# A change to a kernel

A Trainium2 kernel in raw Bass. Each change is traced through the code before it is run; then its result is given, and at the end why.

## The inputs

From the reference program:

~~~python
kernel_name = 'mk_adaln_d1_jaxref_r8_4a8789'
_drawn_inputs = setup_inputs
def setup_inputs(seed: int=0):
    np.random.seed(seed)
    _w = jnp.asarray
    def _L0_attn_setup():
        import jax, jax.numpy as jnp
        import numpy as np
        N_HEAD = 16
        key = jax.random.key(seed)
        k1, k2, k3 = jax.random.split(key, 3)
        B, T, C = (4, 256, 256)
        x = jax.random.normal(k1, (B, T, C), dtype=jnp.float32)
        w_attn = jax.random.normal(k2, (C, 3 * C), dtype=jnp.float32) * (1.0 / np.sqrt(C))
        b_attn = jnp.zeros((3 * C,), dtype=jnp.float32)
        w_proj = jax.random.normal(k3, (C, C), dtype=jnp.float32) * (1.0 / np.sqrt(C))
        b_proj = jnp.zeros((C,), dtype=jnp.float32)
        return {'x': x, 'w_attn': w_attn, 'b_attn': b_attn, 'w_proj': w_proj, 'b_proj': b_proj}
    _L0_attn_in = _L0_attn_setup()
    def _L0_ffn_setup():
        import jax, jax.numpy as jnp
        import numpy as np
        GROUP_SIZE = 64
        def ternary_quant(w_fp32, g=GROUP_SIZE):
            w = w_fp32.astype(jnp.bfloat16)
            w_g = w.reshape(-1, g)
            scale = jnp.clip(jnp.mean(jnp.abs(w_g), axis=-1, keepdims=True), 1e-08, None)
            q = jnp.clip(jnp.round(w_g / scale), -1, 1)
            w_hat = (q * scale).reshape(w.shape)
            return w + jax.lax.stop_gradient(w_hat - w)
        def rms_norm(x):
            eps = jnp.finfo(x.dtype).eps.astype(jnp.float32)
            xf = x.astype(jnp.float32)
            inv = jax.lax.rsqrt(jnp.mean(xf * xf, axis=-1, keepdims=True) + eps)
            return (xf * inv).astype(x.dtype)
        key = jax.random.key(seed)
        k1, k2, k3 = jax.random.split(key, 3)
        B, S, D = (2, 256, 256)
        H = 4 * D
        x = jax.random.normal(k1, (B, S, D), dtype=jnp.float32).astype(jnp.bfloat16)
        w_gate_up = jax.random.normal(k2, (2 * H, D), dtype=jnp.float32) * 0.02
        w_proj = jax.random.normal(k3, (D, H), dtype=jnp.float32) * 0.02
        return {'x': x, 'w_gate_up': w_gate_up, 'w_proj': w_proj}
    _L0_ffn_in = _L0_ffn_setup()
    _L0_c = _w((lambda *s: np.random.randn(*s).astype(np.float32) * 0.05)(4, 256))
    _L0_wmod = _w((lambda *s: np.random.randn(*s).astype(np.float32) * 0.05)(256, 6 * 256) * 256 ** (-0.5))
    _d = {'L0_attn_x': _L0_attn_in['x'], 'L0_attn_w_attn': _L0_attn_in['w_attn'], 'L0_attn_b_attn': _L0_attn_in['b_attn'], 'L0_attn_w_proj': _L0_attn_in['w_proj'], 'L0_attn_b_proj': _L0_attn_in['b_proj'], 'L0_ffn_w_gate_up': _L0_ffn_in['w_gate_up'], 'L0_ffn_w_proj': _L0_ffn_in['w_proj'], 'L0_c': _L0_c, 'L0_wmod': _L0_wmod}
    _x0 = _d['L0_attn_x']
    _d['L0_attn_x'] = jax.random.normal(jax.random.fold_in(jax.random.key(seed), 1), (4, 256, 256), dtype=_x0.dtype)
    del _x0
    return _d
def setup_inputs(seed=0):
    import zlib
    import numpy as np
    out = dict(_drawn_inputs(seed))
    spreads = {'L0_attn_b_attn': (0.0, 0.293), 'L0_attn_b_proj': (0.0, 0.303)}
    factors = {}
    for name, (base, spread) in spreads.items():
        noise = np.random.default_rng([zlib.crc32(name.encode()), seed]).standard_normal(out[name].shape)
        drawn = base * np.exp(spread * noise) if base else spread * noise
        out[name] = jnp.asarray(drawn.astype(out[name].dtype))
    for name, factor in factors.items():
        out[name] = (out[name] * factor).astype(out[name].dtype)
    return out
~~~

## The kernel

This version passes the check below. Parts that the changes do not touch are left out, as marked.

~~~python
from contextlib import ExitStack
import concourse.bass as bass
from concourse import mybir
F32 = mybir.dt.float32
F32R = mybir.dt.float32r
BF16 = mybir.dt.bfloat16
U16 = mybir.dt.uint16
ALU = mybir.AluOpType
ACT = mybir.ActivationFunctionType
AX = mybir.AxisListType
P = 128
BANK = 512
H = 16
# ... lines 14 to 19 left out
NU = H // 2
NRING = 3
NX = 2
QCH = 3
def plan(B, HT):
# ... lines 25 to 50 stand in the diff
        steps += [gu[0], ("pv", i, 1)]
        if ok(i + 2):
            steps.append(("v", i + 2))
        steps.append(gu[1])
        if ok(i + 1):
# ... lines 56 to 62 stand in the diff
    steps += [("gu", B - 1, u) for u in range(HT // 2)] + [("down", B - 1), ("ss", B - 1)]
    return [s for s in steps if s]
def number(steps, kinds):
    return {s: n for n, s in enumerate(s for s in steps if s[0] in kinds)}
def adaln_block(nc, x, w_attn, b_attn, w_proj, b_proj, w_gate_up, w_down, c, wmod, out):
    B, T, C = x.shape
    D = C // H
    CT = C // P
    QB = T // P
    HID = w_down.shape[1]
    HT = HID // P
    GT = 2 * HT
    GU = HT // 2
# ... lines 76 to 78 left out
    KX = KS + SHIFT_PARTS
    NQ = GT * C + CT * HID
    QW = NQ // QCH
# ... lines 82 to 89 stand in the diff
            return ctx.enter_context(nc.sbuf_tensor(name, shape, dt))
        def sem(name):
            return ctx.enter_context(nc.semaphore(name))
        xs = sb("xs", [P, B, QB, C])
        c_sb = sb("c_sb", [B, C])
        wat = sb("wat", [P, CT, 3 * C])
        wpr = sb("wpr", [P, CT, C])
        bqk_rows = sb("bqk_rows", [2, C])
        bqk_by_channel = sb("bqk_by_channel", [2, C])
        bqk = sb("bqk", [P, CT, 2])
        bv = sb("bv", [P, C])
        bpr = sb("bpr", [P, C])
        wguT = sb("wguT", [P, CT, 2 * HID], F32R)
        wdnT = sb("wdnT", [P, HT, C], F32R)
# ... lines 104 to 108 left out
        ident = sb("ident", [P, P])
        ident16 = sb("ident16", [P, P], BF16)
        maskq = sb("maskq", [P, 2, P], BF16)
# ... lines 112 to 118 stand in the diff
        gate = sb("gate", [P, B, 2, C])
        bnst = sb("bnst", [P, QB, 6])
        stat = sb("stat", [P, QB, 2])
# ... lines 122 to 125 left out
        qk32 = sb("qk32", [P, 2 * CT, T])
        qkp = sb("qkp", [P, 3, 2 * CT, T], BF16)
# ... lines 128 to 137 left out
        x1 = [sb(f"x1_{i}", [P, QB, C]) for i in range(2)]
# ... lines 139 to 153 left out
        hb = sb("hb", [P, HT, T])
        hsq = sb("hsq", [P, HT, T])
        hp = sb("hp", [P, 2, HT, T], F32R)
        h2p = sb("h2p", [P, 2, CT, T], F32R)
        qst.append(sb("qst1", [KX, H, T], BF16))
# ... lines 159 to 166 stand in the diff
        const_zero, const_ready, vz_zero, ones_ready = (
            sem(n) for n in ("const_zero", "const_ready", "vz_zero", "ones_ready"))
        ring_full, bank_full = sem("ring_full"), sem("bank_full")
        ring_free = [sem(f"ring_free{i}") for i in range(NRING)]
        bank_free = [sem(f"bank_free{i}") for i in range(NX)]
        csil_ready, grow_ready = sem("csil_ready"), sem("grow_ready")
        wb_ready, wmask_ready, wsign_ready, wmag_ready, what_ready, wq_ready = (
            sem(n) for n in ("wb_ready", "wmask_ready", "wsign_ready", "wmag_ready", "what_ready", "wq_ready"))
        dve_step, pool_step = sem("dve_step"), sem("pool_step")
        var_ready, rstd_ready, xn_ready = sem("var_ready"), sem("rstd_ready"), sem("xn_ready")
        qkhi_ready, wmin_ready, sum_ready = sem("qkhi_ready"), sem("wmin_ready"), sem("sum_ready")
        part_ready, parts_out, stack_in, shift_ready, shift_in = (
            sem(n) for n in ("part_ready", "parts_out", "stack_in", "shift_ready", "shift_in"))
        xn2_var, rstd2_ready, xr_ready, x1_ready, xn2_ready, h2lo_ready = (
            sem(n) for n in ("xn2_var", "rstd2_ready", "xr_ready", "x1_ready", "xn2_ready", "h2lo_ready"))
        silu_ready, hhi_ready, hlo_ready, sq_ready, rinv_ready, out_ready, out_sent = (
            sem(n) for n in ("silu_ready", "hhi_ready", "hlo_ready", "sq_ready", "rinv_ready",
                             "out_ready", "out_sent"))
        def ring(*step):
            return U[RING[step] % NRING]
        def bank(*step):
            return X[BANKS[step] % NX]
        def frees(*step):
            if step in RING:
                return ring_free[RING[step] % NRING]
            return bank_free[BANKS[step] % NX]
        def filled(eng, *step):
            if step in RING:
                eng.wait_ge(ring_full, RING[step] + 1)
            else:
                eng.wait_ge(bank_full, BANKS[step] + 1)
        def read(eng, *step):
            if step in RING:
                eng.wait_ge(frees(*step), RING[step] // NRING + 1)
            else:
                eng.wait_ge(frees(*step), BANKS[step] // NX + 1)
# ... lines 203 to 223 stand in the diff
                sp.wait_ge(parts_out, 16 * 3 * (b + 1))
# ... lines 225 to 231 stand in the diff
                    sp.dma_start(qst[b % 2][rows, :, :],
                                 scratch[b % 2, 0:n, 0].rearrange("i (d h) n -> i d (h n)", h=H)).then_inc(stack_in, 16)
                    sp.dma_start(kst[b % 2][rows, :, :],
                                 scratch[b % 2, top:top + 1, 1].rearrange("i (d h) n -> i d (h n)", h=H)
                                 .to_broadcast([n, D, H * T])).then_inc(stack_in, 16)
                    row += n * D
            def send_shift(b):
                read(sp, "maxT", b)
                for i in range(SHIFT_PARTS):
                    sp.dma_start(qst[b % 2][KS + i:KS + i + 1, :, :], mparts[:, i, :]).then_inc(shift_in, 16)
# ... lines 242 to 250 stand in the diff
                    write_parts(i + 2)
                if i >= 2:
# ... lines 253 to 257 left out
            for b in range(B - 2, B):
                send_out(b)
# ... lines 260 to 266 stand in the diff
            for m in (ident, ident16):
                nc.gpsimd.affine_select(out=m[:, :], in_=m[:, :], compare_op=ALU.not_equal, fill=1.0, base=0,
                                        pattern=[[-1, P]], channel_multiplier=1).then_inc(const_ready, 1)
            nc.gpsimd.affine_select(out=maskq[:, :, :], in_=maskq[:, :, :], compare_op=ALU.is_ge, fill=MASKED, base=0,
# ... lines 271 to 291 stand in the diff
                pool.wait_ge(pool_step, b + 1)
                for q in range(QB):
                    nc.gpsimd.tensor_tensor(xr[:, q, :], xs[:, b, q, :], gbp[:, :], ALU.add).then_inc(xr_ready, 1)
            def scaled(i):
                mask = wmask[:, i * QW:(i + 1) * QW].rearrange("p (g n) -> p g n", n=GROUP)
                pool.wait_ge(wmask_ready, i + 1)
                nc.gpsimd.tensor_tensor(mask, mask, wscale[:, i * QG:(i + 1) * QG].unsqueeze(2).to_broadcast([P, QG, GROUP]),
                                        ALU.mult).then_inc(wmag_ready, 1)
            def hidden_low(b, u):
                n = GU * b + u
                pool.wait_ge(hhi_ready, n + 1)
                nc.gpsimd.tensor_tensor(hp[:, 1, 2 * u:2 * u + 2, :], hb[:, 2 * u:2 * u + 2, :],
                                        hp[:, 0, 2 * u:2 * u + 2, :].bitcast(F32), ALU.subtract).then_inc(hlo_ready, 1)
            def less_weights(i):
                cols = slice(i * QW, (i + 1) * QW)
                pool.wait_ge(what_ready, i + 1)
                nc.gpsimd.tensor_tensor(wmask[:, cols], wmask[:, cols], wb[:, cols], ALU.subtract)\
                    .then_inc(wmin_ready, 1)
            def square_sum(b, u):
                n = GU * b + u
                pool.wait_ge(sq_ready, n + 1)
                if u >= 2:
                    pool.wait_ge(sum_ready, GU * b + u - 1)
                if u >= 1:
                    nc.gpsimd.tensor_tensor(hsq[:, 0:2, :], hsq[:, 0:2, :], hsq[:, 2 * u:2 * u + 2, :],
                                            ALU.add).then_inc(sum_ready, 1)
                if u == GU - 1:
                    pool.wait_ge(sum_ready, GU * b + u)
                    nc.gpsimd.tensor_tensor(hsq[:, 0, :], hsq[:, 0, :], hsq[:, 1, :], ALU.add).then_inc(sum_ready, 1)
# ... lines 321 to 325 left out
            def rsqrt2(b):
                rsqrt(xn2_var, b + 1, rstd, vareps, rstd2_ready)
# ... lines 328 to 334 left out
            pool.wait_ge(rstd_ready, 2)
            pool.wait_ge(vz_zero, 2)
            nc.gpsimd.memset(kst[1][KS:KX, :, :], 1.0).then_inc(ones_ready, 1)
            pool.wait_ge(ones_ready, 2)
# ... lines 339 to 346 stand in the diff
                    rsqrt1(i + 3)
                residual(i)
                if i == 0:
# ... lines 350 to 383 stand in the diff
                nc.scalar.activation(dst.rearrange("p (d h) -> p d h", h=H), src.rearrange("p (h d) -> p d h", d=D),
                                     ACT.Copy).then_inc(done, 1)
            act.wait_ge(bqk_in, 16)
            by_channel(bqk_by_channel[:, :], bqk_rows[:, :], bqk_ordered)
            act.wait_ge(wqk_in, 16)
# ... lines 389 to 398 left out
            def modulated1(b):
                if b == 0:
                    read(act, "modc", 0)
                else:
                    filled(act, "v", b - 1)
                modulated("trA", b, 2, 0, (hT,))
            def modulated2(b):
# ... lines 406 to 408 left out
                modulated("tr2", b, 6, 4, (h2, h2p[:, 0, :, :]))
            def qk(b):
                filled(act, "qk", b)
# ... lines 412 to 428 stand in the diff
                    filled(act, "pv", b - 1, u // (NU // CT))
                nc.scalar.activation(probs[:, u, :], ring("st", b, u)[:, :, :].rearrange("p a n -> p (a n)")[:, 0:UW],
                                     ACT.Exp, scale=SCALE).then_inc(frees("st", b, u), 1)
# ... lines 432 to 448 left out
            def weight_signs(i):
                cols = slice(i * QW, (i + 1) * QW)
                act.wait_ge(wb_ready, i + 1)
                nc.scalar.activation(wsign[:, cols], wb[:, cols], ACT.Sign).then_inc(wsign_ready, 1)
            def weights(n):
# ... lines 454 to 461 left out
                nc.scalar.activation(dst, src, ACT.Copy).then_inc(frees("wT", n), 1)
            modulated1(0)
            qk(0)
            modulated1(1)
# ... lines 466 to 485 stand in the diff
                        weights(2 * u - 1)
# ... lines 487 to 492 stand in the diff
                        silu(i - 1, u)
                        hidden_high(i - 1, u - 1)
# ... lines 495 to 505 left out
        def _(dve):
            steps = [0]
            def link(*instructions):
                for ins in instructions:
# ... lines 510 to 519 stand in the diff
                                            ALU.subtract, ALU.mult).then_inc(done, 1)
            def csil_columns():
                filled(dve, "modT")
                nc.vector.tensor_copy(bqk[:, :, :], bank("modT")[:, CT * B:CT * B + 2 * CT].rearrange("p (t s) -> p t s", s=2))
                nc.vector.tensor_copy(csT[:, :, :], bank("modT")[:, 0:CT * B].rearrange("p (t b) -> p t b", b=B))\
# ... lines 525 to 531 left out
            def gates():
                filled(dve, "grow")
                raw = bank("grow")[0:B, :]
                sgn, mag, res = grow[:, 0, :], grow[:, 1, :], grow[:, 2, :]
                link(nc.vector.tensor_scalar(sgn, raw, 0.0, 2.0, ALU.is_ge, ALU.mult))
                nc.vector.scalar_tensor_tensor(mag, sgn, -1.0, raw, ALU.add, ALU.mult).then_inc(frees("grow"), 1)
                read(dve, "grow")
                link(nc.vector.tensor_scalar_max(mag, mag, 0.25))
                nc.vector.scalar_tensor_tensor(res, sgn, -1.0, mag, ALU.add, ALU.mult).then_inc(grow_ready, 1)
# ... lines 541 to 551 left out
            def threshold(i):
                mag = wmask[:, i * QW:(i + 1) * QW].rearrange("p (g n) -> p g n", n=GROUP)
                thr = wthr[:, i * QG:(i + 1) * QG]
                nc.vector.tensor_tensor(mag, mag, thr.unsqueeze(2).to_broadcast([P, QG, GROUP]),
                                        ALU.is_gt).then_inc(wmask_ready, 1)
            def signed(i):
                w = wmask[:, i * QW:(i + 1) * QW]
                dve.wait_ge(wsign_ready, i + 1)
                dve.wait_ge(wmag_ready, i + 1)
                nc.vector.tensor_tensor(w, w, wsign[:, i * QW:(i + 1) * QW], ALU.mult).then_inc(what_ready, 1)
            def plus_weights(i):
                w = wmask[:, i * QW:(i + 1) * QW]
                dve.wait_ge(wmin_ready, i + 1)
                nc.vector.tensor_tensor(w, w, wb[:, i * QW:(i + 1) * QW], ALU.add).then_inc(wq_ready, 1)
            def layernorm1(b):
                dve.wait_ge(x_in[b], 16)
                if b >= 1:
# ... lines 569 to 579 stand in the diff
                    filled(dve, "pv", b - 2, CT - 1)
                for kb in range(QB):
                    dst = vz[b % 2][:, kb, :, :].rearrange("p (j a) n -> p j (a n)", a=2)
                    src = bank("v", b)[:, kb * C:(kb + 1) * C].rearrange("p (j a n) -> p j a n", a=2, n=D)
                    bias = bv[:, :].rearrange("p (j a n) -> p j a n", a=2, n=D)
                    for a in range(2):
                        last = nc.vector.tensor_tensor(dst[:, :, 48 * a:48 * a + D], src[:, :, a, :], bias[:, :, a, :],
                                                       ALU.add)
# ... lines 588 to 603 stand in the diff
                    filled(dve, "maxT", b - 1)
                r = ring("m", b, u)
# ... lines 606 to 616 left out
                nc.vector.tensor_tensor(mparts[:, 1, :], m, mparts[:, 0, :], ALU.subtract).then_inc(frees("maxT", b), 1)
            def y(b, t):
                filled(dve, "pv", b, t)
                if b >= 1 and t == 0:
                    filled(dve, "wo", b - 1)
                link(nc.vector.reciprocal(rden[:, :], bank("pv", b, t)[:, T:2 * T]))
                nc.vector.tensor_tensor(yT[:, t, :], bank("pv", b, t)[:, 0:T], rden[:, :], ALU.mult)\
# ... lines 624 to 629 stand in the diff
                last.then_inc(frees("wo", b), 1)
# ... lines 631 to 644 stand in the diff
                    dve.wait_ge(sq_ready, GU * (b - 1) + u + 1)
                    dve.wait_ge(hlo_ready, GU * (b - 1) + u + 1)
                nc.vector.tensor_tensor(hb[:, 2 * u:2 * u + 2, :].rearrange("p a n -> p (a n)"), sg[:, u % 2, :],
                                        ring("gu", b, u)[:, 1, :], ALU.mult).then_inc(frees("gu", b, u), 1)
            def mean_square(b):
                filled(dve, "ss", b)
                nc.vector.tensor_scalar(ms[:, :], bank("ss", b)[:, 0:QB], 1.0 / HID, RMS_EPS, ALU.mult, ALU.add)\
# ... lines 652 to 655 left out
                last = [nc.vector.scalar_tensor_tensor(att[:, q, :], bank("down", b)[:, q * C:(q + 1) * C],
                                                       rinv[:, q:q + 1], gate[:, b, 1, :], ALU.mult, ALU.mult)
                        for q in range(QB)][-1]
# ... lines 659 to 673 left out
            for n in range(3):
                part(1, n)
            values(1)
            for u in range(NU):
                maxima(0, u)
            shifts(0)
            magnitudes(0)
# ... lines 681 to 698 stand in the diff
                        signed(0)
# ... lines 700 to 720 stand in the diff
                    hidden(i - 1, 1)
# ... lines 722 to 748 stand in the diff
                    nc.tensor.transpose(bank("modT")[:, t * B:(t + 1) * B], c_sb[:, t * P:(t + 1) * P], ident[0:B, 0:B])
                for t in range(CT):
                    last = nc.tensor.transpose(bank("modT")[:, CT * B + 2 * t:CT * B + 2 * t + 2], bqk_by_channel[:, t * P:(t + 1) * P],
# ... lines 752 to 766 left out
            def gate_rows():
                pe.wait_ge(gates_in, 16)
                for n, j in enumerate((2, 5)):
                    for k in range(CT):
# ... lines 771 to 779 stand in the diff
                    for q in range(QB):
                        last = nc.tensor.transpose(bank(step, b)[:, t * T + q * P:t * T + (q + 1) * P],
# ... lines 782 to 793 left out
            def v(b):
                if b == 0:
                    pe.wait_ge(wv_in, 16)
                for q in range(QB):
                    for k in range(CT):
                        last = mm(bank("v", b)[:, q * C:(q + 1) * C], hT[:, k, q * P:(q + 1) * P], wat[:, k, 2 * C:3 * C],
                                  start=(k == 0), stop=(k == CT - 1))
                return last
            def scores(b, u):
                q_, k_, r = qst[b % 2], kst[b % 2], ring("m", b, u)
                pe.wait_ge(stack_in, 16 * 6 * (b + 1))
                for a in range(2):
                    h = 2 * u + a
                    mm(r[:, 0, a * T:(a + 1) * T], q_[0:KS, h, P:T], k_[0:KS, h, :], start=(a == 0), stop=False)
                mm(r[:, 0, :].rearrange("p (a n) -> p a n", n=T)[:, :, P:T], ident16[:, :], maskq[:, :, :],
                   start=False, stop=True)
# ... lines 810 to 817 left out
                    last = nc.tensor.transpose(bank("maxT", b)[0:H, q * P:(q + 1) * P], nmax[:, q, :], ident[:, :])
# ... lines 819 to 861 left out
            def gate_up(b, u):
# ... lines 863 to 872 left out
                return last
            def down(b):
# ... lines 875 to 892 stand in the diff
                    if n < 8:
                        g, t = divmod(n, CT)
                        src = (4 * g + i) * C + t * P
                        pe.wait_ge(wq_ready, 1 if g < 2 else 2)
                    else:
                        src = GT * C + (i % 2) * HID + (2 * (n - 8) + i // 2) * P
                        pe.wait_ge(wq_ready, QCH)
# ... lines 900 to 906 stand in the diff
            for step in STEPS:
                if step in RING:
# ... lines 909 to 917 left out
def kernel(**inputs):
# ... lines 919 to 924 left out
    for name in INS:
        a = np.ascontiguousarray(inputs[name])
        arrays[f"in_{name}"] = a
        args.append(nc.dram_tensor(f"in_{name}", a.shape, mb.dt.from_np(a.dtype), kind="ExternalInput").ap())
    shape = arrays["in_L0_attn_x"].shape
    args.append(nc.dram_tensor("out_x", shape, mb.dt.float32, kind="ExternalOutput").ap())
# ... lines 931 to 933 left out
~~~

## The check

Each version is built for the chip and then run in the instruction-level simulator with its race detector on. The run must end, and the outputs must be finite and agree with the reference within bounds. A version can fail by a data race, a semaphore race, a deadlock, NaN or inf, wrong values, a read of memory that it has not written, or a refusal by the build. The simulator fills memory that was never written with NaN and refuses most reads of bytes that still belong to an earlier tile.

## Change 1, to the kernel above

~~~diff
--- before.py
+++ after.py
@@ -25,26 +25,21 @@
     ok = lambda b: 0 <= b < B
     steps = [("modT",), ("trA", 0), ("modc", 0), ("qk", 0), ("v", 0), ("trA", 1), ("qk", 1), ("grow",), ("modc", 1),
              ("v", 1)]
-    for u in range(NU):
-        steps.append(("m", 0, u))
-        if u < B:
-            steps.append(("gate", u))
-    steps += [("maxT", 0), ("trA", 2), ("qk", 2)]
+    steps += [("m", 0, u) for u in range(NU)] + [("maxT", 0), ("trA", 2), ("qk", 2)]
     for i in range(B):
-        if i >= 1 and ok(i + 2):
-            steps.append(("trA", i + 2))
+        last = i == B - 1
         for u in range(NU):
             steps.append(("st", i, u))
             if ok(i + 1):
                 steps.append(("m", i + 1, u))
             if u == 0 and i >= 1 and ok(i + 2):
                 steps.append(("qk", i + 2))
-            if u == 1 and ok(i - 1):
-                steps.append(("tr2", i - 1))
             if u == 2 and ok(i - 2):
                 steps += [("down", i - 2), ("ss", i - 2)]
-            if u == 5:
+            if u == 5 - last:
                 steps.append(("pv", i, 0))
+            if u == 1 + 3 * last and ok(i - 1):
+                steps.append(("tr2", i - 1))
             if u in (3, 4) and i == 1:
                 steps += [("wT", 2 * u - 2), ("wT", 2 * u - 1)]
         gu = [("gu", i - 1, u) for u in range(HT // 2)] if i >= 1 else [None] * 4
@@ -56,7 +51,10 @@
             steps.append(("maxT", i + 1))
         if i == 0:
             steps += [("wT", n) for n in range(4)]
-        steps += [("wo", i), gu[2], gu[3]]
+        steps.append(("wo", i))
+        if ok(i + 3):
+            steps.append(("trA", i + 3))
+        steps += [gu[2], gu[3]]
         if i == 1:
             steps += [("wT", n) for n in range(8, 12)]
     steps += [("down", B - 2), ("ss", B - 2), ("tr2", B - 1)]
@@ -82,8 +80,9 @@
     QG = QW // GROUP
     STEPS = plan(B, HT)
     RING = number(STEPS, ("qk", "st", "m", "gu"))
-    BANKS = number(STEPS, ("modT", "modc", "grow", "gate", "trA", "v", "pv", "wo", "down", "ss", "tr2", "maxT", "wT"))
+    BANKS = number(STEPS, ("modT", "modc", "grow", "trA", "v", "pv", "wo", "down", "ss", "tr2", "maxT", "wT"))
     scratch = nc.dram_tensor("qk_parts", (2, 3, 2, C, T), BF16, kind="Internal").ap()
+    gate_scratch = nc.dram_tensor("gates", (B, 2 * C), F32, kind="Internal").ap()
     ctx = ExitStack()
     with ctx:
         def sb(name, shape, dt=F32):
@@ -112,7 +111,6 @@
         maskk = sb("maskk", [P, 2, P], BF16)
         onesz = sb("onesz", [P, 2, 32])
         onescol = sb("onescol", [P, 1])
-        pick = sb("pick", [B, B, P])
         expo = sb("expo", [P, QB])
         csT = sb("csT", [P, CT, B])
         modc = sb("modc", [P, 8, B])
@@ -159,8 +157,9 @@
         U = [ctx.enter_context(nc.psum_tensor(f"U{i}", [P, 2, BANK], F32)) for i in range(NRING)]
         X = [ctx.enter_context(nc.psum_tensor(f"X{i}", [P, BANK], F32)) for i in range(NX)]
         x_in = [sem(f"x_in{b}") for b in range(B)]
-        c_in, wmod_in, bqk_in, wqk_in, wv_in, wpr_in, bias_in = (
-            sem(n) for n in ("c_in", "wmod_in", "bqk_in", "wqk_in", "wv_in", "wpr_in", "bias_in"))
+        c_in, wmod_in, bqk_in, wqk_in, wv_in, wpr_in, bv_in, bpr_in, gates_out, gate_in = (
+            sem(n) for n in ("c_in", "wmod_in", "bqk_in", "wqk_in", "wv_in", "wpr_in", "bv_in", "bpr_in",
+                             "gates_out", "gate_in"))
         bqk_ordered, wqk_ordered = sem("bqk_ordered"), sem("wqk_ordered")
         gates_in = sem("gates_in")
         wraw_in = [sem(f"wraw_in{i}") for i in range(QCH)]
@@ -203,21 +202,30 @@
         block = ctx.enter_context(nc.Block())
         @block.sync
         def _(sp):
-            sp.dma_start(xs[:, 0, :, :], x[0].rearrange("(q p) c -> p q c", p=P)).then_inc(x_in[0], 16)
+            def load_x(b):
+                sp.dma_start(xs[:, b, :, :], x[b].rearrange("(q p) c -> p q c", p=P)).then_inc(x_in[b], 16)
+            def load_ternary(i):
+                src = (w_gate_up[i * QW // C * P:(i + 1) * QW // C * P, :] if i < QCH - 1 else w_down)
+                sp.dma_start(wraw[:, i * QW:(i + 1) * QW].rearrange("p (t n) -> p t n", n=C if i < QCH - 1 else HID),
+                             src.rearrange("(t p) n -> p t n", p=P)).then_inc(wraw_in[i], 16)
             wa = w_attn.rearrange("(t p) n -> p t n", p=P)
+            load_x(0)
             sp.dma_start(wqk_raw[:, :, :], wa[:, :, 0:2 * C]).then_inc(wqk_in, 16)
-            sp.dma_start(xs[:, 1, :, :], x[1].rearrange("(q p) c -> p q c", p=P)).then_inc(x_in[1], 16)
+            load_x(1)
             sp.dma_start(wat[:, :, 2 * C:3 * C], wa[:, :, 2 * C:3 * C]).then_inc(wv_in, 16)
-            for b in range(2, B):
-                sp.dma_start(xs[:, b, :, :], x[b].rearrange("(q p) c -> p q c", p=P)).then_inc(x_in[b], 16)
+            sp.dma_start(bv[:, :], b_attn[2 * C:3 * C].unsqueeze(0).to_broadcast([P, C])).then_inc(bv_in, 16)
+            load_x(2)
+            sp.dma_start(wmod_sb[:, :, 2 * C:6 * C],
+                         wmod.rearrange("(t p) n -> p t n", p=P)[:, :, 2 * C:6 * C]).then_inc(gates_in, 16)
+            load_ternary(0)
             def write_parts(b):
                 if b >= 2:
                     sp.wait_ge(stack_in, 16 * 6 * (b - 1))
                 for i in range(3):
                     if i == 0:
-                        sp.wait_ge(qkhi_ready, b + 1)
+                        sp.wait_ge(qkhi_ready, 2 * CT * (b + 1))
                     else:
-                        sp.wait_ge(part_ready, 3 * b + 1 + i)
+                        sp.wait_ge(part_ready, 6 * b + 4 + i)
                     sp.dma_start(scratch[b % 2, i].rearrange("s (t p) n -> p (s t) n", p=P),
                                  qkp[:, i, :, :]).then_inc(parts_out, 16)
             def read_parts(b):
@@ -225,7 +233,7 @@
                 if b >= 2:
                     filled(sp, "st", b - 2, NU - 1)
                 if b == 1:
-                    filled(sp, "gate", B - 1)
+                    filled(sp, "modc", 1)
                 row = 0
                 for n, top in ((3, 0), (2, 1), (1, 2)):
                     rows = slice(row, row + n * D)
@@ -242,9 +250,20 @@
             def send_out(b):
                 sp.wait_ge(out_ready, b + 1)
                 sp.dma_start(out[b].rearrange("(q p) c -> p q c", p=P), ob[:, :, :]).then_inc(out_sent, 16)
-            for b in range(2):
-                write_parts(b)
-                read_parts(b)
+            write_parts(0)
+            read_parts(0)
+            for i in range(1, QCH):
+                load_ternary(i)
+            load_x(3)
+            sp.wait_ge(grow_ready, 1)
+            sp.dma_start(gate_scratch[:, :], grow[:, 2, :]).then_inc(gates_out, 16)
+            write_parts(1)
+            sp.wait_ge(gates_out, 16)
+            sp.dma_start(gate[:, :, :, :].rearrange("p b a n -> p (b a n)"),
+                         gate_scratch.rearrange("b n -> (b n)").unsqueeze(0).to_broadcast([P, 2 * B * C])).then_inc(gate_in, 16)
+            read_parts(1)
+            sp.dma_start(bpr[:, :], b_proj.unsqueeze(0).to_broadcast([P, C])).then_inc(bpr_in, 16)
+            sp.dma_start(wpr[:, :, :], w_proj.rearrange("(t p) n -> p t n", p=P)).then_inc(wpr_in, 16)
             send_shift(0)
             for i in range(B):
                 if i + 2 < B:
@@ -260,7 +279,7 @@
             sp.wait_ge(out_sent, 16 * B)
         @block.gpsimd
         def _(pool):
-            zeros = (ident, ident16, maskq, maskk, onesz, pick)
+            zeros = (ident, ident16, maskq, maskk, onesz)
             for m in zeros:
                 nc.gpsimd.memset(m[:], 0.0).then_inc(const_zero, 1)
             pool.wait_ge(const_zero, len(zeros))
@@ -271,21 +290,18 @@
                                     pattern=[[0, 2], [-1, P]], channel_multiplier=1).then_inc(const_ready, 1)
             nc.gpsimd.affine_select(out=maskk[:, :, :], in_=maskk[:, :, :], compare_op=ALU.is_ge, fill=MASKED, base=0,
                                     pattern=[[0, 2], [1, P]], channel_multiplier=-1).then_inc(const_ready, 1)
-            nc.gpsimd.affine_select(out=pick[:, :, :], in_=pick[:, :, :], compare_op=ALU.not_equal, fill=1.0, base=0,
-                                    pattern=[[-1, B], [0, P]], channel_multiplier=1).then_inc(const_ready, 1)
             for a in range(2):
                 nc.gpsimd.memset(onesz[:, a, D * a:D * a + D], 1.0).then_inc(const_ready, 1)
             nc.gpsimd.memset(onescol[:, :], 1.0).then_inc(const_ready, 1)
             nc.gpsimd.memset(expo[:, :], -0.5).then_inc(const_ready, 1)
-            pool.wait_ge(const_ready, 9)
+            pool.wait_ge(const_ready, 8)
             def rsqrt(ready, count, out_, in_, done):
                 pool.wait_ge(ready, count)
                 nc.gpsimd.tensor_tensor(out_[:, :], in_[:, :], expo[:, :], ALU.pow).then_inc(done, 1)
             def residual(b):
                 if b == 0:
-                    pool.wait_ge(bias_in, 32)
-                    read(pool, "gate", B - 1)
-                    read(pool, "gate", B - 2)
+                    pool.wait_ge(bpr_in, 16)
+                    pool.wait_ge(gate_in, 16)
                 if b >= 1:
                     pool.wait_ge(x1_ready, b)
                 nc.gpsimd.tensor_tensor(gbp[:, :], gate[:, b, 0, :], bpr[:, :], ALU.mult).then_inc(pool_step, 1)
@@ -339,8 +355,9 @@
             rsqrt1(2)
             scaled(0)
             for i in range(B):
-                if i >= 1:
-                    rsqrt2(i - 1)
+                if i == 1:
+                    scaled(2)
+                    less_weights(1)
                 if i >= 2:
                     inverse_rms(i - 2)
                 if i + 3 < B:
@@ -350,34 +367,26 @@
                     less_weights(0)
                     scaled(1)
                 if i == 1:
-                    less_weights(1)
-                    scaled(2)
                     less_weights(2)
                 if i >= 1:
-                    for u in range(GU):
+                    for u in range(GU // 2):
                         hidden_low(i - 1, u)
                         square_sum(i - 1, u)
-            rsqrt2(B - 1)
+                rsqrt2(i)
+                if i >= 1:
+                    for u in range(GU // 2, GU):
+                        hidden_low(i - 1, u)
+                        square_sum(i - 1, u)
             inverse_rms(B - 2)
-            for u in range(GU):
-                hidden_low(B - 1, u)
+            for u in range(GU - 1):
                 square_sum(B - 1, u)
             inverse_rms(B - 1)
         @block.scalar
         def _(act):
             act.dma_start(c_sb[:, :], c).then_inc(c_in, 16)
             act.dma_start(bqk_rows[:, :], b_attn[0:2 * C].rearrange("(s n) -> s n", s=2)).then_inc(bqk_in, 16)
-            wm = wmod.rearrange("(t p) n -> p t n", p=P)
-            act.dma_start(wmod_sb[:, :, 0:2 * C], wm[:, :, 0:2 * C]).then_inc(wmod_in, 16)
-            act.dma_start(wmod_sb[:, :, 2 * C:6 * C], wm[:, :, 2 * C:6 * C]).then_inc(gates_in, 16)
-            act.dma_start(bv[:, :], b_attn[2 * C:3 * C].unsqueeze(0).to_broadcast([P, C])).then_inc(bias_in, 16)
-            act.dma_start(bpr[:, :], b_proj.unsqueeze(0).to_broadcast([P, C])).then_inc(bias_in, 16)
-            for i in range(QCH):
-                src = (w_gate_up[i * QW // C * P:(i + 1) * QW // C * P, :].rearrange("(t p) n -> p t n", p=P)
-                       if i < QCH - 1 else w_down.rearrange("(t p) n -> p t n", p=P))
-                act.dma_start(wraw[:, i * QW:(i + 1) * QW].rearrange("p (t n) -> p t n", n=C if i < QCH - 1 else HID),
-                              src).then_inc(wraw_in[i], 16)
-            act.dma_start(wpr[:, :, :], w_proj.rearrange("(t p) n -> p t n", p=P)).then_inc(wpr_in, 16)
+            act.dma_start(wmod_sb[:, :, 0:2 * C],
+                          wmod.rearrange("(t p) n -> p t n", p=P)[:, :, 0:2 * C]).then_inc(wmod_in, 16)
             act.wait_ge(c_in, 16)
             nc.scalar.activation(c_sb[:, :], c_sb[:, :], ACT.Silu).then_inc(csil_ready, 1)
             def by_channel(dst, src, done):
@@ -412,17 +421,11 @@
                 if b == 0:
                     read(act, "modT")
                 if b >= 1:
-                    act.wait_ge(part_ready, 3 * b)
+                    act.wait_ge(part_ready, 6 * b)
                     act.wait_ge(parts_out, 16 * 3 * b)
-                for o, done in ((qkp[:, 0, :, :], qkhi_ready), (qk32, frees("qk", b))):
-                    for t in range(2 * CT):
-                        last = nc.scalar.activation(o[:, t, :], ring("qk", b)[:, t // CT, (t % CT) * T:(t % CT + 1) * T],
-                                                    ACT.Identity, bias=bqk[:, t % CT, t // CT:t // CT + 1])
-                    last.then_inc(done, 1)
-            def gates(b):
-                filled(act, "gate", b)
-                nc.scalar.activation(gate[:, b, :, :].rearrange("p a n -> p (a n)"), bank("gate", b)[:, :],
-                                     ACT.Copy).then_inc(frees("gate", b), 1)
+                for t in range(2 * CT):
+                    nc.scalar.activation(qkp[:, 0, t, :], ring("qk", b)[:, t // CT, (t % CT) * T:(t % CT + 1) * T],
+                                         ACT.Identity, bias=bqk[:, t % CT, t // CT:t // CT + 1]).then_inc(qkhi_ready, 1)
             def probabilities(b, u):
                 filled(act, "st", b, u)
                 if b >= 1:
@@ -466,20 +469,17 @@
             qk(1)
             for i in range(QCH):
                 cast_weights(i)
-            for b in range(B):
-                gates(b)
-            for i in range(QCH):
-                weight_signs(i)
+            weight_signs(0)
             modulated1(2)
             qk(2)
+            for i in range(1, QCH):
+                weight_signs(i)
             for i in range(B):
-                if i >= 1 and i + 2 < B:
-                    modulated1(i + 2)
                 for u in range(NU):
                     probabilities(i, u)
                     if u == 0 and i >= 1 and i + 2 < B:
                         qk(i + 2)
-                    if u == 1 and i >= 1:
+                    if u == 1 + 3 * (i == B - 1) and i >= 1:
                         modulated2(i - 1)
                     if u in (3, 4) and i == 1:
                         weights(2 * u - 2)
@@ -487,6 +487,8 @@
                 if i == 0:
                     for n in range(4):
                         weights(n)
+                if i + 3 < B:
+                    modulated1(i + 3)
                 if i >= 1:
                     silu(i - 1, 0)
                     for u in range(1, GU):
@@ -510,10 +512,11 @@
                     ins.then_inc(dve_step, 1)
                 steps[0] += len(instructions)
                 dve.wait_ge(dve_step, steps[0])
-            def layernorm(src, ready, n, rsq, done):
+            def moments(src, ready):
                 link(*[nc.vector.bn_stats(bnst[:, q, :], src[:, q, :]) for q in range(QB)])
                 link(*[nc.vector.bn_aggr(stat[:, q, :], bnst[:, q, :]) for q in range(QB)])
                 nc.vector.tensor_scalar_add(vareps[:, :], stat[:, :, 1], LN_EPS).then_inc(ready, 1)
+            def normalized(src, n, rsq, done):
                 dve.wait_ge(rsq, n)
                 for q in range(QB):
                     nc.vector.tensor_scalar(xn[:, q, :], src[:, q, :], stat[:, q, 0:1], rstd[:, q:q + 1],
@@ -569,11 +572,12 @@
                     filled(dve, "trA", b - 1)
                 if b >= 4:
                     filled(dve, "tr2", b - 4)
-                layernorm(xs[:, b, :, :], var_ready, b + 1, rstd_ready, xn_ready)
+                moments(xs[:, b, :, :], var_ready)
+                normalized(xs[:, b, :, :], b + 1, rstd_ready, xn_ready)
             def values(b):
                 filled(dve, "v", b)
                 if b == 0:
-                    dve.wait_ge(bias_in, 32)
+                    dve.wait_ge(bv_in, 16)
                 if b <= 1:
                     dve.wait_ge(vz_zero, 2)
                 else:
@@ -588,16 +592,21 @@
                 last.then_inc(frees("v", b), 1)
             def part(b, n):
                 if n == 0:
+                    filled(dve, "qk", b)
+                    for t in range(2 * CT):
+                        dve.wait_ge(qkhi_ready, 2 * CT * b + CT * (t // CT + 1))
+                        ins = nc.vector.scalar_tensor_tensor(
+                            qk32[:, t, :], ring("qk", b)[:, t // CT, (t % CT) * T:(t % CT + 1) * T],
+                            bqk[:, t % CT, t // CT:t // CT + 1], qkp[:, 0, t, :], ALU.add, ALU.subtract)
+                        ins.then_inc(part_ready if t < 2 * CT - 1 else frees("qk", b), 1)
+                elif n == 1:
                     read(dve, "qk", b)
-                    dve.wait_ge(qkhi_ready, b + 1)
-                    ins = nc.vector.tensor_tensor(qk32[:, :, :], qk32[:, :, :], qkp[:, 0, :, :], ALU.subtract)
-                elif n == 1:
-                    dve.wait_ge(part_ready, 3 * b + 1)
-                    ins = nc.vector.tensor_copy(qkp[:, 1, :, :], qk32[:, :, :])
+                    dve.wait_ge(part_ready, 6 * b + 3)
+                    nc.vector.tensor_copy(qkp[:, 1, :, :], qk32[:, :, :]).then_inc(part_ready, 2)
                 else:
-                    dve.wait_ge(part_ready, 3 * b + 2)
-                    ins = nc.vector.tensor_tensor(qkp[:, 2, :, :], qk32[:, :, :], qkp[:, 1, :, :], ALU.subtract)
-                ins.then_inc(part_ready, 1)
+                    dve.wait_ge(part_ready, 6 * b + 5)
+                    nc.vector.tensor_tensor(qkp[:, 2, :, :], qk32[:, :, :], qkp[:, 1, :, :], ALU.subtract)\
+                        .then_inc(part_ready, 1)
             def maxima(b, u):
                 filled(dve, "m", b, u)
                 if b >= 1 and u == 0:
@@ -624,6 +633,7 @@
                     .then_inc(frees("pv", b, t), 1)
                 read(dve, "pv", b, t)
             def add_attention(b):
+                dve.wait_ge(gate_in, 16)
                 filled(dve, "wo", b)
                 last = [nc.vector.tensor_tensor(att[:, q, :], bank("wo", b)[:, q * C:(q + 1) * C], gate[:, b, 0, :],
                                                 ALU.mult) for q in range(QB)][-1]
@@ -631,14 +641,20 @@
                 read(dve, "wo", b)
                 dve.wait_ge(xr_ready, QB * (b + 1))
                 nc.vector.tensor_tensor(x1[b % 2][:, :, :], att[:, :, :], xr[:, :, :], ALU.add).then_inc(x1_ready, 1)
-            def layernorm2(b):
+            def moments2(b):
                 dve.wait_ge(x1_ready, b + 1)
+                moments(x1[b % 2], xn2_var)
+            def normalized2(b):
                 filled(dve, "trA", min(b + 3, B - 1))
-                layernorm(x1[b % 2], xn2_var, b + 1, rstd2_ready, xn2_ready)
+                normalized(x1[b % 2], b + 1, rstd2_ready, xn2_ready)
             def h2_low(b):
                 read(dve, "tr2", b)
                 nc.vector.tensor_tensor(h2p[:, 1, :, :], h2[:, :, :], h2p[:, 0, :, :].bitcast(F32), ALU.subtract)\
                     .then_inc(h2lo_ready, 1)
+            def hidden_low(b, u):
+                dve.wait_ge(hhi_ready, GU * b + u + 1)
+                nc.vector.tensor_tensor(hp[:, 1, 2 * u:2 * u + 2, :], hb[:, 2 * u:2 * u + 2, :],
+                                        hp[:, 0, 2 * u:2 * u + 2, :].bitcast(F32), ALU.subtract).then_inc(hlo_ready, 1)
             def hidden(b, u):
                 dve.wait_ge(silu_ready, GU * b + u + 1)
                 if b >= 1:
@@ -681,18 +697,18 @@
             threshold(0)
             for i in range(B):
                 a, m, f, d = i + 2 < B, i + 1 < B, i >= 1, i >= 2
-                if f:
-                    layernorm2(i - 1)
                 for u in range(NU):
                     if m:
                         maxima(i + 1, u)
                     if a and u >= 1 and u <= 3:
                         part(i + 2, u - 1)
-                    if f and u == 3:
-                        h2_low(i - 1)
-                    if d and u == 3:
+                    if u == 4 and d:
                         mean_square(i - 2)
-                        output(i - 2)
+                    if u == 5:
+                        if f:
+                            h2_low(i - 1)
+                        if d:
+                            output(i - 2)
                     if u == 4 and i + 3 < B:
                         layernorm1(i + 3)
                     if i == 0 and u == 4:
@@ -700,21 +716,18 @@
                     if i == 0 and u == 6:
                         magnitudes(1)
                     if i == 1 and u == 0:
-                        signed(1)
-                    if i == 1 and u == 2:
                         plus_weights(1)
+                        signed(2)
                     if u == 6:
                         y(i, 0)
-                if i == 1:
-                    signed(2)
                 if i == 0:
                     plus_weights(0)
-                if f:
-                    hidden(i - 1, 0) if i != 1 else None
-                y(i, 1)
+                    threshold(1)
                 if i == 1:
                     plus_weights(2)
-                    hidden(0, 0)
+                if f:
+                    hidden(i - 1, 0)
+                y(i, 1)
                 if a:
                     values(i + 2)
                 if f:
@@ -722,27 +735,32 @@
                 if m:
                     shifts(i + 1)
                 if i == 0:
-                    threshold(1)
                     magnitudes(2)
                 add_attention(i)
+                moments2(i)
+                if i == 0:
+                    threshold(2)
+                    signed(1)
                 if f:
                     hidden(i - 1, 2)
+                normalized2(i)
+                if f:
                     hidden(i - 1, 3)
-                if i == 0:
-                    threshold(2)
-            layernorm2(B - 1)
             mean_square(B - 2)
             output(B - 2)
             h2_low(B - 1)
             for u in range(GU):
                 hidden(B - 1, u)
+                if u >= 1:
+                    hidden_low(B - 1, u - 1)
+            hidden_low(B - 1, GU - 1)
             mean_square(B - 1)
             output(B - 1)
         @block.tensor
         def _(pe):
             mm = nc.tensor.matmul
             def mod_transposed():
-                pe.wait_ge(const_ready, 9)
+                pe.wait_ge(const_ready, 8)
                 pe.wait_ge(csil_ready, 1)
                 pe.wait_ge(bqk_ordered, 1)
                 for t in range(CT):
@@ -771,9 +789,6 @@
                         last = mm(bank("grow")[0:B, n * C:(n + 1) * C], csT[:, k, :], wmod_sb[:, k, j * C:(j + 1) * C],
                                   start=(k == 0), stop=(k == CT - 1))
                 return last
-            def gate_all(b):
-                pe.wait_ge(grow_ready, 1)
-                return mm(bank("gate", b)[:, :], pick[:, b, :], grow[:, 2, :], start=True, stop=True)
             def transposed(step, b):
                 pe.wait_ge(xn_ready if step == "trA" else xn2_ready, QB * (b + 1))
                 for t in range(CT):
@@ -875,18 +890,23 @@
                 if b == 0:
                     for n in (10, 11):
                         read(pe, "wT", n)
-                for q in range(QB):
-                    for i in range(HT):
-                        if q == 0 and i % 2 == 0:
-                            pe.wait_ge(hlo_ready, GU * b + i // 2 + 1)
+                for i in range(HT):
+                    if i % 2 == 0:
+                        pe.wait_ge(hlo_ready, GU * b + i // 2 + 1)
+                    for q in range(QB):
                         for part in range(2):
                             last = mm(bank("down", b)[:, q * C:(q + 1) * C], hp[:, part, i, q * P:(q + 1) * P],
-                                      wdnT[:, i, :], start=(i == 0 and part == 0), stop=(i == HT - 1 and part == 1))
+                                      wdnT[:, i, :], start=(i == 0 and q == 0 and part == 0),
+                                      stop=(i == HT - 1 and part == 1))
                 return last
             def squares(b):
-                pe.wait_ge(sum_ready, GU * (b + 1))
+                tiles = (0,) if b < B - 1 else (0, 1, HT - 2, HT - 1)
+                pe.wait_ge(sq_ready, GU * (b + 1))
+                pe.wait_ge(sum_ready, GU * (b + 1) if b < B - 1 else GU * b + GU - 2)
                 for q in range(QB):
-                    last = mm(bank("ss", b)[:, q:q + 1], hsq[:, 0, q * P:(q + 1) * P], onescol[:, :], start=True, stop=True)
+                    for i in tiles:
+                        last = mm(bank("ss", b)[:, q:q + 1], hsq[:, i, q * P:(q + 1) * P], onescol[:, :],
+                                  start=(i == 0), stop=(i == tiles[-1]))
                 return last
             def weights(n):
                 for i in range(4):
@@ -900,7 +920,7 @@
                     last = nc.tensor.transpose(bank("wT", n)[:, 0:BANK // 2].bitcast(BF16)[:, i * P:(i + 1) * P],
                                                wmask[:, src:src + P], ident16[:, :])
                 return last
-            run = {"modT": mod_transposed, "modc": mod_columns, "grow": gate_rows, "gate": gate_all,
+            run = {"modT": mod_transposed, "modc": mod_columns, "grow": gate_rows,
                    "trA": lambda b: transposed("trA", b), "tr2": lambda b: transposed("tr2", b), "qk": q_and_k,
                    "v": v, "m": scores, "maxT": maxima, "st": shifted_scores, "pv": weighted_values,
                    "wo": projection, "gu": gate_up, "down": down, "ss": squares, "wT": weights}
~~~

### Trace

1. The diff, in order.
 - Plan: the "gate" steps go; "trA" moves after "wo" of i-3; "tr2" and "pv 0" shift in the last trip.
 - `gate_scratch` in DRAM replaces `pick` and the PE broadcast; `bias_in` splits into `bv_in`, `bpr_in`; `gates_out`, `gate_in` are new.
 - SP takes over most loads. `qkhi_ready` becomes 4 per batch and `part_ready` 6.
 - Pool: `const_ready` is 8; `rsqrt2`, `scaled` and `less_weights` are reordered; `hidden_low` of the last batch leaves.
 - Act: `qk` writes only `qkp[:, 0]`; `gates` goes; the signs are reordered.
 - DVE: `part(b, 0)` reads the qk ring slot and frees it; layernorm is split; `hidden_low` is added; threshold, signed and hidden are reordered.
 - PE: `down` interleaves q; `squares` reads four tiles in the last batch.

2. Constants. The removed memset of `pick` drops with the tuple, since the wait uses `len(zeros)`. One `affine_select` increment is gone, so the count goes from 9 to 8, and both the Pool and PE waits say 8. They agree.

3. Gate path. Does the broadcast read written bytes? `grow[:, 2, :]` is written by DVE with `grow_ready`. SP waits on it, stores [B, 2C], waits for `gates_out` 16, then loads `gate` and increments `gate_in` by 16. `residual(0)` and `add_attention` wait for 16. DRAM order b, then 2C, matches `p (b a n)`. Each DMA has its own full count of 16, which the Trainium skill's DMA page requires before the data counts as landed. Closed.

4. `part_ready`. With CT = 2, `part(b, 0)` gives increments at t = 0, 1, 2, so 3. n = 1 adds 2 and n = 2 adds 1, so 6. The waits are 6b+3, 6b+5, and in `write_parts` 6b+5 and 6b+6. For b = 2 that is 15, 17, 17, 18. `act.wait_ge(part_ready, 6 * b)` matches too.

5. Do Act and DVE collide on the qk slot's PSUM? `U` is [P, 2, 512] fp32, so `t // CT` picks the bank. DVE waits for `2*CT*b + CT*(t//CT+1)`: for b = 0, 2 before bank 0 and 4 before bank 1. Act has finished each bank by then. The `scalar_tensor_tensor` has one PSUM tensor input and one SBUF input, which is legal. `bqk` is visible through `read(act, "modT")` followed by `qkhi_ready`. `qk32` overwrites after part 2 of the previous batch, ordered through Act's wait for 6b. Closed.

6. The slot is now freed by DVE: `ins.then_inc(part_ready if t < 2 * CT - 1 else frees("qk", b), 1)`. Previously Act freed it. Can PE need the slot before DVE reaches `part`? Ring numbers for qk, st, m, gu with NRING = 3:
 - qk0 = 0, qk1 = 1, m(0,0..7) = 2..9, qk2 = 10.
 - Loop i = 0: st(0,0) = 11, m(1,0) = 12, st(0,1) = 13, m(1,1) = 14.
 - The added qk step inside the loop needs `i >= 1`, so nothing else enters here.
 qk2 takes slot 10 % 3 = 1, and st(0,1) takes slot 13 % 3 = 1. Before st(0,1) may overwrite it, slot 1 needs the frees of steps 1, 4, 7 and 10, which is 4. PE's step loop is left out after `if step in RING:`, but the slot reuse needs that count whatever its form.

7. DVE at that point. Before the loop it runs parts 1, `values(1)`, `maxima(0, u)`, `shifts(0)`, `magnitudes(0)`, `threshold(0)`. In trip i = 0, u = 0 it runs `maxima(1, 0)`, served by step 12. At u = 1 the code is:
 `if m: maxima(i + 1, u)` then `if a and u >= 1 and u <= 3: part(i + 2, u - 1)`.
 So `maxima(1, 1)` comes first. It opens with `filled(dve, "m", b, u)`, a wait for `ring_full` >= 15. `part(2, 0)`, the only code that frees step 10, stands behind it in the same queue.

8. Does another engine break the tie? PE follows STEPS in order: step 14 comes after step 13, and step 13 waits for the free of step 10. Act has only added to `qkhi_ready` for batch 2; its old `last.then_inc(done, 1)` on `frees("qk", b)` is removed. Pool and SP touch no `ring_free`. The cycle is: PE at st(0,1) waits for DVE's `part(2, 0)`; DVE waits in `maxima(1, 1)` for PE's m(1,1), issued after st(0,1). Could `ring_free[1]` reach 4 otherwise? Step 13's own free comes only after it is filled. No.

9. Is it special to trip 0? For i = 1 the order is st(1,0), m(2,0), qk3, st(1,1), m(2,1), st(1,2). The slot of qk3 is reused by st(1,2), which comes after m(2,1), so DVE passes `maxima(2, 1)` and frees it. Only the first trip closes the cycle, because qk2 sits in front of st(0,0), one place earlier relative to the m steps.

10. `down`. One `start` at i = 0, q = 0, part 0 clears the bank's bits; q = 1 then finds clear bits and overwrites, later ones add. This is the Trainium skill's PSUM idiom for disjoint columns. Closed as far as the bits go.

11. `squares` for b = 3: `square_sum` u = 0, 1, 2 gives 2 increments, and the wait is GU*b + 2 = 14. Tiles 0 and 1 hold the sums of 0..5; 6 and 7 are raw and covered by `sq_ready` 16. Every square is counted once.

12. `hlo_ready` now has two producers. Can DVE's batch 3 increments mix with Pool's for batch 2? DVE first passes `mean_square(B - 2)`, which needs `ss`, whose `sum_ready` of 12 follows Pool's last `hidden_low` of batch 2 in its chain. Ordered.

13. Weighing. The riskier-looking edits, namely the gate broadcast, the shared PSUM slot and the two producers, all close. The cycle between PE step 13 and DVE `maxima(1, 1)` holds on every schedule, because both queues are in order, and it is met before any output. The aliasing lines behind `read_parts(1)` are left out and leave a small doubt about an earlier race. The forecast is a hang early in the attention loop of batch 0.

Verdict before the run: it deadlocks (chance of passing: 4 in 100).

### Result

The version failed with a semaphore race.

~~~text
SemaphoreRace: SP (I-88) increments semaphore 149:stack_in from 96 to 112 and is not ordered after PE (I-1236)'s wait for it >= 96, which can be met by SP (I-67) (incremented it to 16), SP (I-68) (incremented it to 32), SP (I-69) (incremented it to 48), SP (I-70) (incremented it to 64), SP (I-71) (incremented it to 80), SP (I-72) (incremented it to 96) and also by SP (I-68) (incremented it to 32), SP (I-69) (incremented it to 48), SP (I-70) (incremented it to 64), SP (I-71) (incremented it to 80), SP (I-72) (incremented it to 96) and this update: on hardware the wait may pass after either.
~~~

## Why change 1 failed

Another version passed the same check. Against the failing version (the hunks that bear on the fault; 2 others are left out):

~~~diff
--- before.py
+++ after.py
@@ -173,9 +173,10 @@
             sem(n) for n in ("wb_ready", "wmask_ready", "wsign_ready", "wmag_ready", "what_ready", "wq_ready"))
         dve_step, pool_step = sem("dve_step"), sem("pool_step")
         var_ready, rstd_ready, xn_ready = sem("var_ready"), sem("rstd_ready"), sem("xn_ready")
+        stack_in = [sem(f"stack_in{i}") for i in range(2)]
         qkhi_ready, wmin_ready, sum_ready = sem("qkhi_ready"), sem("wmin_ready"), sem("sum_ready")
-        part_ready, parts_out, stack_in, shift_ready, shift_in = (
-            sem(n) for n in ("part_ready", "parts_out", "stack_in", "shift_ready", "shift_in"))
+        part_ready, parts_out, shift_ready, shift_in = (
+            sem(n) for n in ("part_ready", "parts_out", "shift_ready", "shift_in"))
         xn2_var, rstd2_ready, xr_ready, x1_ready, xn2_ready, h2lo_ready = (
             sem(n) for n in ("xn2_var", "rstd2_ready", "xr_ready", "x1_ready", "xn2_ready", "h2lo_ready"))
         silu_ready, hhi_ready, hlo_ready, sq_ready, rinv_ready, out_ready, out_sent = (
@@ -220,7 +221,7 @@
             load_ternary(0)
             def write_parts(b):
                 if b >= 2:
-                    sp.wait_ge(stack_in, 16 * 6 * (b - 1))
+                    sp.wait_ge(stack_in[b % 2], 16 * 6 * (b // 2))
                 for i in range(3):
                     if i == 0:
                         sp.wait_ge(qkhi_ready, 2 * CT * (b + 1))
@@ -238,10 +239,10 @@
                 for n, top in ((3, 0), (2, 1), (1, 2)):
                     rows = slice(row, row + n * D)
                     sp.dma_start(qst[b % 2][rows, :, :],
-                                 scratch[b % 2, 0:n, 0].rearrange("i (d h) n -> i d (h n)", h=H)).then_inc(stack_in, 16)
+                                 scratch[b % 2, 0:n, 0].rearrange("i (d h) n -> i d (h n)", h=H)).then_inc(stack_in[b % 2], 16)
                     sp.dma_start(kst[b % 2][rows, :, :],
                                  scratch[b % 2, top:top + 1, 1].rearrange("i (d h) n -> i d (h n)", h=H)
-                                 .to_broadcast([n, D, H * T])).then_inc(stack_in, 16)
+                                 .to_broadcast([n, D, H * T])).then_inc(stack_in[b % 2], 16)
                     row += n * D
             def send_shift(b):
                 read(sp, "maxT", b)
@@ -693,6 +694,7 @@
             for u in range(NU):
                 maxima(0, u)
             shifts(0)
+            part(2, 0)
             magnitudes(0)
             threshold(0)
             for i in range(B):
@@ -700,15 +702,17 @@
                 for u in range(NU):
                     if m:
                         maxima(i + 1, u)
-                    if a and u >= 1 and u <= 3:
+                    if a and u == 1 and i >= 1:
+                        part(i + 2, 0)
+                    if a and u in (2, 3):
                         part(i + 2, u - 1)
                     if u == 4 and d:
                         mean_square(i - 2)
                     if u == 5:
-                        if f:
-                            h2_low(i - 1)
                         if d:
                             output(i - 2)
+                        if f and m:
+                            h2_low(i - 1)
                     if u == 4 and i + 3 < B:
                         layernorm1(i + 3)
                     if i == 0 and u == 4:
@@ -816,7 +822,7 @@
                 return last
             def scores(b, u):
                 q_, k_, r = qst[b % 2], kst[b % 2], ring("m", b, u)
-                pe.wait_ge(stack_in, 16 * 6 * (b + 1))
+                pe.wait_ge(stack_in[b % 2], 16 * 6 * (b // 2 + 1))
                 for a in range(2):
                     h = 2 * u + a
                     mm(r[:, 0, a * T:(a + 1) * T], q_[0:KS, h, P:T], k_[0:KS, h, :], start=(a == 0), stop=False)
~~~

`read_parts(0)` issues six DMAs on `stack_in` (I-67 to I-72), 6 × 16 = 96. `scores(0, u)` waits `pe.wait_ge(stack_in, 16 * 6 * (b + 1))`, which is 96. `read_parts(1)` adds to the same semaphore, and its first DMA is likely I-88 (96 to 112). No wait of SP counts the first six on `stack_in` or shows that PE has passed its wait for 96: `write_parts(1)` skips its `stack_in` wait because b < 2, and `parts_out` counts other DMAs.

In the passing kernel `filled(sp, "gate", B - 1)` held SP until gate(3), which PE issues after m(0,3), so PE was past its first wait for 96. The change waits for `filled(sp, "modc", 1)`, and modc(1) precedes m(0,0) in `steps`.

The deciding rule is in the message and in the Trainium skill's DMA page: increments of two in-flight DMAs sharing a semaphore can fill each other's count. Thus, for the detector, I-88 can stand in for one of the first six.

The repair gives each parity its own `stack_in[b % 2]`, with counts 96 × (b // 2 + 1). Batch 2 reuses semaphore 0 only after `write_parts` waits for 96 and st(0,7) is filled. This cures the fault.

The trace in hindsight. No step visited `stack_in`. Step 1 omitted the swap to `filled(sp, "modc", 1)`, and step 13 left only a vague doubt about `read_parts(1)`. The removed wait was never weighed. Its place in `steps` against m(0,0), beside the shared 96, showed the race.

The cycle of steps 6 to 9 recounts correctly: qk2 is 10, st(0,1) is 13, m(1,1) is 14. It likely hangs later, not run; the message came first. The passing version lacks it, calling `part(2, 0)` before the loop.

Step 9's "Only the first trip" holds for that cycle, but the trace missed another. In the last trip PE runs pv(3,0) before tr2(2), DVE runs `h2_low(2)` before `output(1)`, and pv(3,0) reuses the bank of down(1). If `output` frees it, as is likely, that is a second cycle, not run; the passing version puts `output` first.

Step 12's order is better closed by `down(2)`, which waits for `hlo_ready` 12 before ss(2).

To carry over. When a change swaps or removes a wait before DMAs that increment a shared semaphore, check that the consumer's earlier wait is passed, or the earlier DMAs fully counted, before the next batch can add to it. The wait may have been protecting the semaphore as well as the buffer.
